# A change to a kernel

A Trainium2 kernel in raw Bass. Each change is traced through the code before it is run; then its result is given, and at the end why.

## The inputs

From the reference program:

~~~python
kernel_name = 'mk_decoder_postln_d1_seqx_r8_e7f242'
~~~

The reference program's inputs, by name, type and shape:

~~~text
x: float32 [32, 128, 128]
ctx_1024: float32 [32, 77, 128]
L0_attn_Wq: float32 [128, 128]
L0_attn_bq: float32 [128]
L0_attn_Wk: float32 [128, 128]
L0_attn_bk: float32 [128]
L0_attn_Wv: float32 [128, 128]
L0_attn_bv: float32 [128]
L0_attn_Wo: float32 [128, 128]
L0_attn_bo: float32 [128]
L0_xattn_W_Q: float32 [16, 128, 64]
L0_xattn_W_K: float32 [16, 128, 64]
L0_xattn_W_V: float32 [16, 128, 64]
L0_xattn_W_O: float32 [1024, 128]
L0_ffn_Wr: float32 [128, 8]
L0_ffn_W1: float32 [8, 128, 512]
L0_ffn_b1: float32 [8, 512]
L0_ffn_W2: float32 [8, 512, 128]
L0_ffn_b2: float32 [8, 128]
~~~

## The kernel

This version passes the check below. Parts that the changes do not touch are left out, as marked.

~~~python
from collections import namedtuple
from contextlib import ExitStack
import concourse.bass as bass
from concourse import mybir
ALU = mybir.AluOpType
ACT = mybir.ActivationFunctionType
AX = mybir.AxisListType
F32 = mybir.dt.float32
F32R = mybir.dt.float32r
BF16 = mybir.dt.bfloat16
I32 = mybir.dt.int32
P = 128
B = 32
PAIRS = B // 2
KEYS = 77
HEADS = 16
DK = 64
HK = HEADS * KEYS
CH = -(-HK // P)
HKP = CH * P
# ... lines 21 to 26 stand in the diff
ROW = P + E
RING_BANKS = 4
# ... lines 29 to 82 left out
TOKENS = B * P
TOPK = max(4, -(-2 * TOKENS // E))
SB = TOPK // P
# ... lines 86 to 90 left out
ROUNDS = 15
# ... lines 92 to 106 left out
def fills_before(at, name):
    bank = bank_of(at, name)
# ... lines 109 to 120 left out
def wait(eng, sem, count):
    if isinstance(count, int) and count <= 0:
        return
    eng.wait_ge(sem, count)
def wait_apart(eng, sem, count, passed):
    wait(eng, sem, count)
    if not isinstance(count, int):
        eng.sem_inc(passed, 1)
def attention_steps(eng, step):
    def at(p, first, nth, turn=None):
# ... lines 131 to 138 left out
def decoder_layer(nc, x, ctx_1024, ctx_rest, WqWkWo, Wv, bqkv, bo, W_Q, W_K, W_V, W_O, Wr, W1, b1, W2, b2, out):
    ctx = ExitStack()
    with ctx:
        def sb(name, shape, dt=F32):
            return ctx.enter_context(nc.sbuf_tensor(name, shape, dt))
        def sem(name):
            return ctx.enter_context(nc.semaphore(name))
        PS = ctx.enter_context(nc.psum_tensor("PS", [P, 8, 512], F32))
        ring = [PS[:, 3 + k, :] for k in range(RING_BANKS)]
        small = PS[:, 7, :]
        ident = sb("ident", [P, P])
        ones = sb("ones", [P, P])
        mhalf = sb("mhalf", [P, 2])
        wv = sb("wv", [P, P])
        brow = sb("brow", [1, P + E * P])
        bcol = sb("bcol", [P, 3])
# ... lines 155 to 164 stand in the diff
            halves = [part(f"heads_{k}", [P, 2 * HEADS, P], F32R) for k in ("hi", "lo")]
            cT = [part(f"cT_{k}", [P, 4 * KEYS], F32R) for k in ("hi", "lo")]
            cmain = [part(f"cmain_{k}", [P, 2, 2 * KEYS_MAIN], F32R) for k in ("hi", "lo")]
            VOeven = part("VOeven", [P, 2 * HKP])
# ... lines 169 to 179 stand in the diff
        cin = sb("cin", [P, 4 * KEYS])
        crin = sb("crin", [P, REST])
# ... lines 182 to 200 left out
        hid = shared3[:, 0:FC * TOPK].rearrange("p (c t) -> p c t", c=FC)
# ... lines 202 to 221 left out
        x2T = sb("x2T", [P, 2, P])
# ... lines 223 to 229 left out
        count = sb("count", [P, 2, 3 + 4], BF16)
        group = sb("group", [P, P], BF16)
        groupi = sb("groupi", [P, P], I32)
        passed = sb("passed", [P, 3 + 4])
# ... lines 234 to 239 left out
        thr8 = sb("thr8", [E, E])
        thrb = sb("thrb", [P, E])
        before = sb("before", [P, P], BF16)
# ... lines 243 to 249 left out
        sloti = sb("sloti", [P, E, B], I32)
        slotlo = sb("slotlo", [P, E, B], I32)
        slothi = sb("slothi", [P, E, B], I32)
        iota = sb("iota", [P, P], I32)
# ... lines 254 to 256 left out
        hot8 = sb("hot8", [P, B, SB], BF16)
        tokens = sb("tokens", [P, B, SB, 2], BF16)
        idx = sb("idx", [P, E, SB], I32)
        zeros = sb("zeros", [P, 2 * P])
        stf = sb("stf", [P, B, 6])
        mvf = sb("mvf", [P, B, 2])
# ... lines 263 to 268 stand in the diff
        wv_in = sem("wv_in")
        small_in = sem("small_in")
# ... lines 271 to 316 left out
        w1_in = sem("w1_in")
        w2_in = sem("w2_in")
# ... lines 319 to 327 stand in the diff
        summed = sem("summed")
        thr8_done = sem("thr8_done")
        thrb_full = sem("thrb_full")
# ... lines 331 to 336 left out
        gathered = [[sem(f"gathered{b}_{h}") for h in range(SB)] for b in range(3)]
        xeT_full = sem("xeT_full")
        xeT_done = sem("xeT_done")
        hid_full = sem("hid_full")
        hid_done = sem("hid_done")
        ye_full = sem("ye_full")
        ye_added = sem("ye_added")
        ye_done = sem("ye_done")
        cleared = sem("cleared")
        scattered = [sem(f"scattered{k}") for k in range(2)]
        fin_x = sem("fin_x")
        landed_in = [sem(f"landed_in{c}") for c in range(B // 4)]
        landed_added = sem("landed_added")
# ... lines 350 to 354 left out
        fin_pool = sem("fin_pool")
# ... lines 356 to 362 stand in the diff
        def ring_wait_free(eng, at, name):
            wait(eng, free[bank_of(at, name)], fills_before(at, name))
        def ring_wait_full(eng, at, name):
            wait(eng, full[bank_of(at, name)], fills_before(at, name) + 1)
# ... lines 367 to 372 stand in the diff
        FOLD = SETUP.index(("fold", 0))
# ... lines 374 to 379 left out
        def setup_copy(k, copy):
            kind, g = SETUP[k]
# ... lines 382 to 404 left out
        def halves_of(at, name, copy):
            kind, u = name
# ... lines 407 to 412 left out
        def rest_half(name):
            kind, u = name
# ... lines 415 to 417 left out
        def _(sp):
# ... lines 419 to 421 left out
            for k, w in enumerate((W_Q, W_K)):
                sp.dma_start(wheadsT[:, k, :, :], w).then_inc(heads_in[k], 16)
            sp.dma_start(wv[:, :], Wv).then_inc(wv_in, 16)
            sp.dma_start(wheadsT[:, 2, :, :], W_V).then_inc(heads_in[2], 16)
            sp.dma_start(won[:, :, :], W_O).then_inc(wo_in, 16)
# ... lines 427 to 455 left out
            def load_rest(at, q, odd, stores):
# ... lines 457 to 459 left out
                to = VO[odd]
# ... lines 461 to 467 stand in the diff
                tab = table.rearrange("(t q e) d -> q t e d", e=2, t=P)
                sp.dma_start(tab[q, :, :, 0:P], x2[parity][:, :, :]).then_inc(stored[parity], 16)
            def step(at):
# ... lines 471 to 485 left out
                if runs("cross", first):
# ... lines 487 to 507 stand in the diff
                    if e:
                        sp.wait_ge(landed_added, B // 4 * (e - 1) + c + 1)
                    sp.dma_start(landed[:, 4 * c:4 * c + 4, :], rows[:, 4 * c:4 * c + 4, :]).then_inc(landed_in[c], 16)
            for c in range(B // 4):
                sp.wait_ge(fin_done, sum(by_act(k) for k in range(c + 1)))
# ... lines 513 to 515 left out
                sp.dma_start(out[:, 4 * c:4 * c + 4, :],
                             fin[:, 4 * c:4 * c + 4, :]).then_inc(out_done, 16)
# ... lines 518 to 526 stand in the diff
        def _(pool):
            pool.memset(ident[:, :], 0.0).then_inc(consts, 1)
            pool.memset(ones[:, :], 1.0).then_inc(consts, 1)
# ... lines 530 to 533 left out
            pool.iota(iota[:, :], [[1, P]], base=0, channel_multiplier=0).then_inc(consts, 1)
            pool.iota(iotab[:, :], [[1, B]], base=0, channel_multiplier=0).then_inc(consts, 1)
            pool.iota(iotap[:, :], [[1, 1]], base=0, channel_multiplier=B).then_inc(consts, 1)
            pool.memset(three[:, 3:4], 0).then_inc(consts, 1)
            pool.iota(three[:, 0:3], [[1, 3]], base=1, channel_multiplier=0).then_inc(consts, 1)
            pool.iota(shifts[:, 0:LEFTS], [[-2, LEFTS]], base=answer_shift(0), channel_multiplier=0).then_inc(consts, 1)
            pool.iota(shifts[:, LEFTS:ROUNDS], [[2, ROUNDS - LEFTS]], base=-answer_shift(LEFTS),
                      channel_multiplier=0).then_inc(consts, 1)
            pool.memset(count[:, :, 3:7], float(TOPK)).then_inc(consts, 1)
            pool.iota(groupi[:, :], [[1, P]], base=0, channel_multiplier=E - 1).then_inc(consts, 1)
# ... lines 544 to 554 left out
            def step(at):
# ... lines 556 to 565 left out
                def main_keys():
                    if parity == 0:
                        wait_apart(pool, ct_lo, nth + 2, passed_pool)
                    if first == 0:
                        ring_wait_full(pool, at, ("VO first", 3))
# ... lines 571 to 599 left out
            def gather(e, first=0, end=SB):
                pool.wait_ge(idx_done, e + 1)
                if e == 0:
                    pool.wait_ge(gates_stored, 16)
                    for k in range(2):
                        pool.wait_ge(stored[k], 16 * PAIRS // 2)
                if e >= 3:
                    pool.wait_ge(ye_done, 2 * (e - 2))
                for h in range(first, end):
                    pool.indirect_dma_start(xg[:, e % 3, h, :], None, table,
                                            bass.IndirectOffsetOnAxis(ap=idx[:, e, h:h + 1], axis=0)
# ... lines 611 to 639 stand in the diff
            for c in range(B // 4):
# ... lines 641 to 643 left out
                pool.tensor_tensor(rsf[:, 4 * c:4 * c + 4], vef[:, 4 * c:4 * c + 4],
                                   mhalf[:, 0:1].to_broadcast([P, 4]), ALU.pow).then_inc(fin_rstd, 1)
# ... lines 646 to 648 left out
        def _(act):
            act.dma_start(brow[:, 0:P], bo.rearrange("(a n) -> a n", a=1)).then_inc(small_in, 16)
            act.dma_start(bcol[:, :], bqkv).then_inc(small_in, 16)
            act.dma_start(wr[:, :], Wr).then_inc(route_in, 16)
            act.dma_start(b1T[:, :], b1).then_inc(route_in, 16)
            act.dma_start(brow[:, P:P + E * P], b2.rearrange("(a e) d -> a (e d)", a=1)).then_inc(route_in, 16)
            def set_up(dst, src, scale):
                if isinstance(dst, tuple):
                    dst = dst[0]
                act.activation(dst, src, ACT.Copy, scale=scale).then_inc(setup_act, 1)
# ... lines 659 to 663 left out
            def copy(at, name, dst, src):
                ring_wait_full(act, at, name)
                act.activation(dst, src, ACT.Copy).then_inc(free[bank_of(at, name)], 1)
            def step(at):
                p, first, nth, turn = at
                parity, phase = first % 2, first % PHASES
                def bank(name):
                    return ring[bank_of(at, name)]
# ... lines 672 to 682 left out
                def copy_half(name, src, dst, last):
                    if not last:
                        ring_wait_full(act, at, name)
# ... lines 686 to 695 left out
                def x1_transposed():
                    wait(act, self_full, 4 * (p + 1) + 4)
                    act.activation(x1T[:, :, :].rearrange("p e t -> p (e t)"), small[:, 0:2 * P],
                                   ACT.Copy).then_inc(self_free, 1)
# ... lines 700 to 711 left out
                def queries_copy():
                    ring_wait_full(act, at, "QK")
                    if first == -1:
                        act.wait_ge(bq_done, 1)
                    act.activation(qT[:, :, :].rearrange("p e t -> p (e t)"), bank("QK")[:, 0:2 * P], ACT.Identity,
                                   bias=bq[:, 0:1], scale=SELF_SCALE)
                    act.activation(kT[:, :, :].rearrange("p e t -> p (e t)"), bank("QK")[:, 2 * P:4 * P], ACT.Identity,
                                   bias=bcol[:, 1:2]).then_inc(free[bank_of(at, "QK")], 1)
                def own_values_copy():
                    copy(at, "V", vs[:, :, :].rearrange("p e t -> p (e t)"), bank("V")[:, 0:2 * P])
                def rest_keys(n):
                    wait(act, cr_in, 16 * n)
                    act.activation(crest[0][:, :], crin[:, :], ACT.Copy).then_inc(cr_hi, 1)
# ... lines 725 to 753 left out
                if runs("ahead", first):
                    wait(act, c_in, 16 * (nth + 2))
                    act.activation(cT[0][:, :], cin[:, :], ACT.Copy).then_inc(ct_hi, 1)
# ... lines 757 to 770 left out
                    self_pT()
# ... lines 772 to 778 stand in the diff
                    heads_copy(mine[3:6])
# ... lines 780 to 795 left out
                if first == PAIRS - 1:
# ... lines 797 to 799 left out
            act.activation(bq[:, :], bcol[:, 0:1], ACT.Copy, scale=SELF_SCALE).then_inc(bq_done, 1)
# ... lines 801 to 823 stand in the diff
                    act.activation(fin[:, b, :], fin[:, b, :], ACT.Identity, bias=nmf[:, b:b + 1],
                                   scale=rsf[:, b:b + 1]).then_inc(fin_done, 1)
        @block.vector
        def _(dve):
            dve.wait_ge(consts, 9)
            for r in range(ROUNDS + 1):
                shift = max(2 * (ROUNDS - 1 - r), 0)
# ... lines 831 to 842 left out
            dve.tensor_scalar(group[:, :], groupi[:, :], 0.0, None, ALU.is_equal).then_inc(group_done, 1)
            def set_up(dst, src, scale):
                if isinstance(dst, tuple):
                    dve.scalar_tensor_tensor(out=dst[1], in0=src, scalar=scale, in1=dst[0].bitcast(F32),
                                             op0=ALU.mult, op1=ALU.subtract).then_inc(setup_dve, 1)
# ... lines 848 to 857 left out
            def link(i):
                links[0] += 1
                i.then_inc(chain, 1)
                dve.wait_ge(chain, links[0])
# ... lines 862 to 865 left out
            def gates_divided(a, z):
# ... lines 867 to 869 left out
                dve.tensor_tensor(gates[:, a:z, :], gates[:, a:z, :], grcp[:, a:z].unsqueeze(2).to_broadcast([P, z - a, E]),
                                  ALU.mult).then_inc(gates_done, 1)
            def step(at):
                p, first, nth, turn = at
                parity, phase = first % 2, first % PHASES
                def second_norm(q, e, par, earlier):
                    wait(dve, rstd2, 2 * q + e + 1)
                    wait(dve, stored[par], 16 * earlier)
                    dve.tensor_scalar(x2[par][:, e, :], r2[:, e, :], mv2[:, e, 0:1], rs2[:, e:e + 1],
                                      ALU.subtract, ALU.mult).then_inc(x2_done, 1)
# ... lines 880 to 929 left out
                def copy(name, dst, src):
                    ring_wait_full(dve, at, name)
                    dve.tensor_copy(dst, src).then_inc(free[bank_of(at, name)], 1)
# ... lines 933 to 1006 left out
                if first == PAIRS - 1:
                    ring_wait_copied(dve, At(PAIRS - 2, PAIRS - 2, None, None), "LG")
# ... lines 1009 to 1015 left out
            ring_wait_copied(dve, At(PAIRS, PAIRS, PAIRS // 2, None), "LG")
            gates_shifted(B - 4, B)
            gates_divided(B - 4, B)
# ... lines 1019 to 1024 stand in the diff
                    i = dve.tensor_scalar(above[:, j, :], gatesT[:, :], now[:, j:j + 1].bitcast(F32), None,
                                          ALU.is_ge, ALU.add, accum_out=count[:, r % 2, j:j + 1])
# ... lines 1027 to 1036 stand in the diff
                    scalar=shifts[:, r:r + 1], in1=nextpat[:, :],
                    op0=ALU.logical_shift_left if r < LEFTS else ALU.logical_shift_right, op1=ALU.bitwise_xor))
# ... lines 1039 to 1045 stand in the diff
                dve.tensor_tensor(taken[:, a:z, 0, :], g[:, a:z, :], t[:, a:z, :], ALU.is_gt)
# ... lines 1047 to 1053 stand in the diff
                link(dve.tensor_tensor_scan(totals[:, part], keep[:, :, :].rearrange("p n b -> p (n b)")[:, part],
                                            whole, 0.0, ALU.mult, ALU.add))
                link(dve.tensor_tensor(slot2[:, a:z, :, :].rearrange(flat), earlier, totals[:, part], ALU.add))
                link(dve.scalar_tensor_tensor(out=slot[:, a:z, :, :].rearrange(flat),
                                              in0=slot2[:, a:z, :, :].rearrange(flat), scalar=-NONE,
                                              in1=taken[:, a:z, :, :].rearrange(flat), op0=ALU.add, op1=ALU.mult))
                link(dve.scalar_tensor_tensor(out=sloti[:, a:z, :], in0=slot[:, a:z, 0, :], scalar=NONE,
# ... lines 1061 to 1063 left out
            def one_hots(e):
# ... lines 1065 to 1070 left out
                dve.tensor_scalar(tokens[:, :, :, 1], hot8[:, :, :], pcol[:, 0:1], None, ALU.mult).then_inc(tokens_done, 1)
                for q in range(4):
                    b = B // 4 * q
                    dve.tensor_tensor(onehot[:, b:b + B // 4, :], columns.unsqueeze(1).to_broadcast([P, B // 4, P]),
                                      slotlo[:, e, b:b + B // 4].unsqueeze(2).to_broadcast([P, B // 4, P]),
                                      ALU.is_equal).then_inc(onehot_done, 1)
            def make_idx(e):
                dve.wait_ge(list_full, e + 1)
                with nc.allow_low_precision(reason="numbers of tokens are whole and below 2 ** 24"):
# ... lines 1080 to 1086 stand in the diff
                    y = y_bank(e, n // 4, n % 4)
                    dve.tensor_tensor(y, y, b2b[:, e, :], ALU.add).then_inc(ye_added, 1)
                    dve.wait_ge(ye_added, blocks_through(e, n))
                    dve.wait_ge(gathered[e % 3][n], 16 * (e // 3 + 1))
                    dve.tensor_scalar(ye[:, e % 2, n, :], y, xg[:, e % 3, n, P + e:P + e + 1], None,
                                      ALU.mult).then_inc(ye_done, 1)
            def results(e, h):
                if e >= 2:
                    dve.wait_ge(scattered[e % 2], 16 * SB * (e // 2))
                dve.wait_ge(ye_full, 2 * e + h + 1)
                y = PS[:, 1 + h, :].rearrange("p (s d) -> p s d", d=P)
                dve.tensor_tensor(y, y, b2b[:, e:e + 1, :].to_broadcast([P, 4, P]), ALU.add).then_inc(ye_added, 1)
                dve.wait_ge(ye_added, 2 * e + h + 1)
                for s in range(4 * h, 4 * h + 4):
                    dve.wait_ge(gathered[e % 3][s], 16 * (e // 3 + 1))
# ... lines 1102 to 1110 stand in the diff
                        dve.wait_ge(landed_added, B // 4 * (e - 1) + c + 1)
                    dve.tensor_tensor(fin[:, 4 * c:4 * c + 4, :], fin[:, 4 * c:4 * c + 4, :],
                                      landed[:, 4 * c:4 * c + 4, :], ALU.add).then_inc(landed_added, 1)
            take(0, 1)
            slots(0, 1)
            one_hots(0)
# ... lines 1117 to 1150 stand in the diff
                    i = dve.bn_stats(stf[:, b, :], fin[:, b, :])
                link(i)
                for b in range(4 * c, 4 * c + 4):
                    i = dve.bn_aggr(mvf[:, b, :], stf[:, b, :])
                link(i)
                dve.tensor_scalar(vef[:, 4 * c:4 * c + 4], mvf[:, 4 * c:4 * c + 4, 1:2].rearrange("p b a -> p (b a)"), EPS,
                                  None, ALU.add).then_inc(fin_var, 1)
# ... lines 1158 to 1165 left out
        def _(pe):
# ... lines 1167 to 1172 left out
            def set_up_unit(k):
                kind, g = SETUP[k]
                for earlier in range(k - 1, -1, -1):
                    if SETUP_BANK[earlier] == SETUP_BANK[k]:
                        setup_wait_copied(pe, earlier)
                        break
                bank = PS[:, SETUP_BANK[k], :]
# ... lines 1180 to 1198 left out
            def step(at):
# ... lines 1200 to 1216 left out
                def values(name):
                    kind, u = name
# ... lines 1219 to 1222 left out
                def rest_values(name):
                    kind, u = name
# ... lines 1225 to 1233 left out
                def cross_pT(q, e):
                    wait(pe, pn_done, 2 * q + e + 1)
                    for g, (a, b) in enumerate(GROUPS):
                        name = ("P2T", e, g)
                        bank = unit(name)
# ... lines 1239 to 1242 left out
                def cross_out(e, par):
                    name = ("AV2", e)
                    bank = unit(name)
# ... lines 1246 to 1253 left out
                def router():
                    bank = unit("LG")
# ... lines 1256 to 1275 left out
                def project_queries():
                    bank = unit("QK")
# ... lines 1278 to 1284 left out
                def project_values():
                    bank = unit("V")
# ... lines 1287 to 1364 left out
                if post:
                    wait(pe, x2_done, 2 * (p - 1) + 2)
                    bank = unit("x2T")
# ... lines 1368 to 1395 left out
            for k in range(RING_BANKS):
# ... lines 1397 to 1425 stand in the diff
                    pe.wait_ge(idx_done, e)
                for b in range(B):
                    if b % (B // 4) == 0:
# ... lines 1429 to 1434 stand in the diff
                    pe.wait_ge(xeT_done, 2 * (e - 1) + h + 1)
                for s in range(4):
                    pe.wait_ge(gathered[e % 3][4 * h + s], 16 * (e // 3 + 1))
                    i = pe.transpose(PS[:, 3 + h, s * P:(s + 1) * P], xg[:, e % 3, 4 * h + s, 0:P], ident[:, :])
                i.then_inc(xeT_full, 1)
# ... lines 1440 to 1497 stand in the diff
    x = a["x"].reshape(PAIRS, 2, P, P)
    heads = {name: a[f"L0_xattn_{name}"].reshape(HEADS // 2, 2, P, DK).transpose(1, 3, 0, 2).reshape(P, HEADS // 2, P)
             for name in ("W_Q", "W_K", "W_V")}
    return {
        "x": _np.stack([x.transpose(0, 2, 1, 3), x.transpose(0, 3, 1, 2)], axis=2),
        "ctx_1024": a["ctx_1024"].reshape(B // 4, 4, KEYS, P).transpose(0, 3, 1, 2).reshape(B // 4, P, 4 * KEYS),
        "ctx_rest": a["ctx_1024"][:, KEYS_MAIN:, :].reshape(PAIRS // PHASES, 2 * PHASES, KEYS_REST, P).transpose(
# ... lines 1505 to 1534 left out
~~~

## The check

Each version is built for the chip and then run in the instruction-level simulator with its race detector on. The run must end, and the outputs must be finite and agree with the reference within bounds. A version can fail by a data race, a semaphore race, a deadlock, NaN or inf, wrong values, a read of memory that it has not written, or a refusal by the build. The simulator fills memory that was never written with NaN and refuses most reads of bytes that still belong to an earlier tile.

## Change 1, to the kernel above

~~~diff
--- before.py
+++ after.py
@@ -21,6 +21,10 @@
 E = 8
 F = 512
 FC = F // P
+LISTED = E - 1
+DENSE = E - 1
+GROUPS_OF_FOUR = B // 4
+IN_ROUTING = 6
 EPS = 1e-5
 SELF_SCALE = -1.0 / 8.0
 CROSS_SCALE = 1.0 / 8.0
@@ -155,10 +159,12 @@
         bq = sb("bq", [P, 1])
         shared1 = sb("shared1", [P, 3 * SB * ROW])
         xg = shared1[:, :].rearrange("p (b s n) -> p b s n", b=3, s=SB)
-        won = sb("won", [P, HEADS // 2, P])
+        with ExitStack() as set_up_only:
+            won = set_up_only.enter_context(nc.sbuf_tensor("won", [P, HEADS // 2, P], F32))
+            wheadsT = set_up_only.enter_context(nc.sbuf_tensor("wheadsT", [P, 3, HEADS // 2, P], F32))
+        xall = sb("xall", [P, B, P])
         wT = sb("wT", [P, 3, P])
         wvo = sb("wvo", [P, 2, P])
-        wheadsT = sb("wheadsT", [P, 3, HEADS // 2, P])
         with ExitStack() as attention:
             def part(name, shape, dt=F32):
                 return attention.enter_context(nc.sbuf_tensor(name, shape, dt))
@@ -169,11 +175,11 @@
         MT = [t[:, 0:HEADS, :] for t in halves]
         NN = [t[:, HEADS:2 * HEADS, :] for t in halves]
         fin = sb("fin", [P, B, P])
-        w1 = sb("w1", [P, E, F])
-        w2 = sb("w2", [P, E, FC, P])
+        w1 = sb("w1", [P, LISTED, F])
+        w2 = sb("w2", [P, LISTED, FC, P])
+        b2b = sb("b2b", [P, E, P])
         wr = sb("wr", [P, E])
         b1T = sb("b1T", [P, E * FC])
-        b2b = sb("b2b", [P, E, P])
         xboth = [sb(f"xboth{k}", [P, 2, 2, P]) for k in range(2)]
         xin = [t[:, 0, :, :] for t in xboth]
         xT = [t[:, 1, :, :] for t in xboth]
@@ -263,6 +269,9 @@
         vef = sb("vef", [P, B])
         rsf = sb("rsf", [P, B])
         nmf = sb("nmf", [P, B])
+        w1d = sb("w1d", [P, F])
+        w2d = sb("w2d", [P, FC, P])
+        weight = sb("weight", [P, B])
         self_in = sem("self_in")
         heads_in = [sem(f"heads_in{k}") for k in range(3)]
         wo_in = sem("wo_in")
@@ -319,9 +328,14 @@
         g_sub = sem("g_sub")
         g_exp = sem("g_exp")
         gates_done = sem("gates_done")
+        wd_in = sem("wd_in")
+        dense_full = sem("dense_full")
+        dense_out = sem("dense_out")
+        dense_added = sem("dense_added")
         late_full = sem("late_full")
         group_done = sem("group_done")
         late_done = sem("late_done")
+        columns_done = sem("columns_done")
         gates_stored = sem("gates_stored")
         gatesT_full = sem("gatesT_full")
         counted = sem("counted")
@@ -356,7 +370,7 @@
         fin_dve = sem("fin_dve")
         out_done = sem("out_done")
         table = nc.dram_tensor("table", [TOKENS, ROW], F32, kind="Internal").ap()
-        spread = [nc.dram_tensor(f"spread{e}", [TOKENS, P], F32, kind="Internal").ap() for e in range(E)]
+        spread = [nc.dram_tensor(f"spread{e}", [TOKENS, P], F32, kind="Internal").ap() for e in range(LISTED)]
         rest = nc.dram_tensor("rest", [PAIRS // PHASES, 2 * PHASES, HEADS, KEYS_REST, P], F32, kind="Internal").ap()
         rest_pairs = rest.rearrange("r (q e) (c h) k d -> (r q) (h k) e c d", e=2, c=2)
         to_clear = [t.rearrange("(q p e) d -> q p (e d)", q=PAIRS, p=P) for t in spread]
@@ -367,6 +381,9 @@
         def ring_wait_copied(eng, at, name):
             wait(eng, free[bank_of(at, name)], fills_before(at, name) + 1)
         HID_BANKS = (5, 6)
+        def hidden_before(e):
+            return FC * IN_ROUTING + 2 * FC * e + FC * sum(e > k for k in TAIL)
+        TAIL = {1: IN_ROUTING, 2: IN_ROUTING + 1}
         CONSTS = 21
         SETUP = [("M", g) for g in range(4)] + [("fold", 0)] + [("N", g) for g in range(4)]
         SETUP_BANK = [0, 1, 2, 0, 1, 2, 0, 1, 2]
@@ -461,7 +478,7 @@
                 for e in range(2):
                     sp.dma_start(to[0:REST, e, 8:10, :], rest_pairs[q][:, e, :, :]).then_inc(rest_in[odd], 16)
             def clear(q):
-                for e in range(E):
+                for e in range(LISTED):
                     sp.dma_start(to_clear[e][q], zeros[:, :]).then_inc(cleared, 16)
             def store(q, parity):
                 wait_apart(sp, x2_done, 2 * q + 2, passed_sp)
@@ -487,21 +504,24 @@
                     clear(p)
                 if runs("post", first):
                     store(p - 1, 1 - parity)
+                if first == PAIRS - 3:
+                    sp.dma_start(w1d[:, :], W1[:, DENSE, :]).then_inc(wd_in, 16)
+                    sp.dma_start(w2d[:, :, :], W2[:, DENSE, :, :]).then_inc(wd_in, 16)
                 if runs("rest 1", first):
                     store_rest(at, 0)
                 if runs("rest 2", first):
                     store_rest(at, 1)
             sp.wait_ge(consts, 18)
             attention_steps(sp, step)
-            sp.dma_start(w1[:, :, :], W1).then_inc(w1_in, 16)
-            sp.dma_start(w2[:, :, :, :], W2).then_inc(w2_in, 16)
+            sp.dma_start(w1[:, :, :], W1[:, 0:LISTED, :]).then_inc(w1_in, 16)
+            sp.dma_start(w2[:, :, :, :], W2[:, 0:LISTED, :, :]).then_inc(w2_in, 16)
             for k in range(2):
                 sp.wait_ge(stored[k], 16 * PAIRS // 2)
             sp.wait_ge(gates_done, 2)
             by_token = table.rearrange("(t b) d -> t b d", t=P)
             sp.dma_start(by_token[:, :, P:ROW], gates[:, :, :]).then_inc(gates_stored, 16)
             sp.dma_start(fin[:, :, :], by_token[:, :, 0:P]).then_inc(fin_x, 16)
-            for e in range(E):
+            for e in range(LISTED):
                 sp.wait_ge(scattered[e % 2], 16 * SB * (e // 2 + 1))
                 rows = spread[e].rearrange("(t b) d -> t b d", t=P)
                 for c in range(B // 4):
@@ -518,9 +538,9 @@
             sp.wait_ge(gates_stored, 16)
             sp.wait_ge(out_done, 16 * (B // 4))
         def blocks_through(e, n):
-            return 2 * e + 1 + (n if e == E - 1 else n // 4)
+            return 2 * e + 1 + (n if e == LISTED - 1 else n // 4)
         def y_bank(e, h, s):
-            if e == E - 1:
+            if e == LISTED - 1:
                 return PS[:, (1, 2, 3, 4)[s], h * P:(h + 1) * P]
             return PS[:, 1 + h, s * P:(s + 1) * P]
         @block.gpsimd
@@ -611,29 +631,29 @@
                                             ).then_inc(gathered[e % 3][h], 16)
             def scatter(e):
                 if e == 0:
-                    pool.wait_ge(cleared, 16 * E * PAIRS)
+                    pool.wait_ge(cleared, 16 * LISTED * PAIRS)
                 for h in range(SB):
                     pool.wait_ge(ye_done, blocks_through(e, h))
                     pool.indirect_dma_start(spread[e], bass.IndirectOffsetOnAxis(ap=idx[:, e, h:h + 1], axis=0),
                                             ye[:, e % 2, h, :], None).then_inc(scattered[e % 2], 16)
             gather(0)
             gather(1)
-            for e in range(E):
-                if e + 2 < E - 1:
+            for e in range(LISTED):
+                if e + 2 < LISTED - 1:
                     gather(e + 2)
-                elif e + 2 == E - 1:
-                    gather(E - 1, 0, SB - 2)
+                elif e + 2 == LISTED - 1:
+                    gather(LISTED - 1, 0, SB - 2)
                 scatter(e)
-                if e + 2 == E - 1:
-                    gather(E - 1, SB - 2, SB)
+                if e + 2 == LISTED - 1:
+                    gather(LISTED - 1, SB - 2, SB)
             def fin_last_batch(c):
                 pool.wait_ge(fin_rstd, c + 1)
                 b = 4 * c + 3
                 pool.tensor_scalar(fin[:, b, :], fin[:, b, :], mvf[:, b, 0:1], rsf[:, b:b + 1],
                                    ALU.subtract, ALU.mult).then_inc(fin_pool, 1)
             def add_last(c):
-                pool.wait_ge(landed_added, B // 4 * (E - 1))
-                pool.wait_ge(landed_in[c], 16 * E)
+                pool.wait_ge(landed_added, B // 4 * (LISTED - 1))
+                pool.wait_ge(landed_in[c], 16 * LISTED)
                 pool.tensor_tensor(fin[:, 4 * c:4 * c + 4, :], fin[:, 4 * c:4 * c + 4, :],
                                    landed[:, 4 * c:4 * c + 4, :], ALU.add).then_inc(last_by_pool, 1)
             add_last(LAST_BY_POOL[0])
@@ -772,7 +792,9 @@
                 if cross:
                     cross_pT(0)
                 if post:
-                    copy(at, "x2T", x2T[:, :, :].rearrange("p e t -> p (e t)"), bank("x2T")[:, 0:2 * P])
+                    ring_wait_full(act, at, "x2T")
+                    act.activation(x2T[:, :, :].rearrange("p e t -> p (e t)"), bank("x2T")[:, 0:2 * P], ACT.Copy)
+                    copy(at, "x2T", xall[:, bass.ds(2 * (p - 1), 2), :].rearrange("p e t -> p (e t)"), bank("x2T")[:, 0:2 * P])
                 if cross:
                     cross_exp(1)
                 if heads:
@@ -801,23 +823,40 @@
             attention_steps(act, step)
             act.wait_ge(g_sub, 2)
             act.activation(gates[:, B - 4:B, :], gates[:, B - 4:B, :], ACT.Exp).then_inc(g_exp, 1)
-            act.wait_ge(late_full, 2)
-            act.activation(b2b[:, :, :].rearrange("p (a b) d -> p a (b d)", a=2), PS[:, 5:7, :],
+            act.wait_ge(late_full, 1)
+            act.activation(b2b[:, :, :].rearrange("p (a b) d -> p a (b d)", a=2), PS[:, 3:5, :],
                            ACT.Copy).then_inc(late_done, 1)
             def copy_rows(e, h):
                 act.wait_ge(xeT_full, 2 * e + h + 1)
                 act.activation(xeT[:, 512 * h:512 * h + 512], PS[:, 3 + h, :], ACT.Copy).then_inc(xeT_done, 1)
-            for e in range(E):
+            def gelu(k, h, c, bias):
+                act.wait_ge(hid_full, k + 1)
+                act.activation(hid[:, c, 512 * h:512 * h + 512], PS[:, HID_BANKS[k % len(HID_BANKS)], :], ACT.Gelu,
+                               bias=b1T[:, bias:bias + 1]).then_inc(hid_done, 1)
+            def dense_copy(g, h):
+                act.wait_ge(dense_full, g + 1)
+                act.activation(xall[:, 4 * g:4 * g + 4, :].rearrange("p b d -> p (b d)"), PS[:, 1 + h, :],
+                               ACT.Copy).then_inc(dense_out, 1)
+            for g in range(IN_ROUTING + 1):
+                if g < IN_ROUTING:
+                    for c in range(FC):
+                        gelu(FC * g + c, g % 2, c, FC * DENSE + c)
+                if g:
+                    dense_copy(g - 1, (g - 1) % 2)
+            for e in range(LISTED):
                 copy_rows(e, 0)
-                if 0 < e < E - 1:
+                if 0 < e < LISTED - 1:
                     copy_rows(e, 1)
                 for n in range(2 * FC):
                     h, c = divmod(n, FC)
-                    if e in (0, E - 1) and n == FC:
+                    if e in (0, LISTED - 1) and n == FC:
                         copy_rows(e, 1)
-                    act.wait_ge(hid_full, 2 * FC * e + n + 1)
-                    act.activation(hid[:, c, 512 * h:512 * h + 512], PS[:, HID_BANKS[(2 * FC * e + n) % len(HID_BANKS)], :], ACT.Gelu,
-                                   bias=b1T[:, FC * e + c:FC * e + c + 1]).then_inc(hid_done, 1)
+                    if n == FC and e - 1 in TAIL:
+                        dense_copy(TAIL[e - 1], 1)
+                    gelu(hidden_before(e) + n, h, c, FC * e + c)
+                if e in TAIL:
+                    for c in range(FC):
+                        gelu(hidden_before(e) + 2 * FC + c, 1, c, FC * DENSE + c)
             for c in range(B // 4):
                 act.wait_ge(fin_shifted, c + 1)
                 for b in range(4 * c, 4 * c + by_act(c)):
@@ -1019,6 +1058,7 @@
             dve.wait_ge(gatesT_full, 1)
             link(dve.tensor_copy(gatesT[:, :], PS[:, 0, 0:2 * P]))
             columns = PS[:, 0, 2 * P:3 * P].bitcast(I32)
+            dve.tensor_copy(columns, iota[:, :]).then_inc(columns_done, 1)
             for r in range(ROUNDS):
                 now = pattern[:, 0, :] if r == 0 else cand[:, r % 2, :]
                 for j in range(3):
@@ -1027,10 +1067,8 @@
                 i.then_inc(counted, 1)
                 dve.tensor_tensor(nextpat[:, :], pattern[:, r + 1, :], now[:, 3:4].to_broadcast([P, 4]),
                                   ALU.bitwise_xor)
-                if r == 0:
-                    link(dve.tensor_copy(columns, iota[:, :]))
                 dve.wait_ge(summed, r + 1)
-                link(dve.tensor_scalar(passed[:, :], PS[:, 1, 0:7], float(TOPK), None, ALU.is_ge, ALU.add,
+                link(dve.tensor_scalar(passed[:, :], PS[:, 0, 3 * P:3 * P + 7], float(TOPK), None, ALU.is_ge, ALU.add,
                                        accum_out=npassed[:, :]))
                 link(dve.scalar_tensor_tensor(
                     out=cand[:, (r + 1) % 2, :], in0=npassed[:, :].bitcast(I32).to_broadcast([P, 4]),
@@ -1039,7 +1077,7 @@
             dve.tensor_scalar(thr8[:, :], ident[0:E, 0:E], cand[0:E, ROUNDS % 2, 3:4].bitcast(F32), None,
                               ALU.mult).then_inc(thr8_done, 1)
             dve.wait_ge(thrb_full, 1)
-            link(dve.tensor_copy(thrb[:, :], PS[:, 1, 8:8 + E]))
+            link(dve.tensor_copy(thrb[:, :], PS[:, 0, 3 * P + 8:3 * P + 8 + E]))
             g = gates[:, :, :].rearrange("p b e -> p e b")
             t = thrb[:, :].unsqueeze(2).to_broadcast([P, E, B])
             def take(a, z):
@@ -1047,7 +1085,7 @@
                 dve.tensor_tensor(taken[:, a:z, 1, :], g[:, a:z, :], t[:, a:z, :], ALU.is_equal).then_inc(taken_done, 1)
             def slots(a, z):
                 dve.wait_ge(prefix_full, 1 if a == 0 else 2)
-                earlier, whole = [PS[:, 4, 2 * B * k:2 * B * (k + 1)] if a == 0 else PS[:, 2 + k, 2 * B * a:2 * B * z]
+                earlier, whole = [PS[:, 4, 2 * B * k:2 * B * (k + 1)] if a == 0 else PS[:, 3 + k, 2 * B * a:2 * B * z]
                                   for k in range(2)]
                 flat = "p e a b -> p (e a b)"
                 part = slice(2 * B * a, 2 * B * z)
@@ -1080,7 +1118,7 @@
                     dve.tensor_reduce(idx[:, e, :], PS[:, 7, 0:2 * SB].rearrange("p (s a) -> p s a", a=2), AX.X,
                                       ALU.add).then_inc(idx_done, 1)
             def last_results():
-                e = E - 1
+                e = LISTED - 1
                 dve.wait_ge(scattered[e % 2], 16 * SB * (e // 2))
                 for n in range(SB):
                     dve.wait_ge(ye_full, blocks_through(e, n))
@@ -1102,9 +1140,26 @@
                 dve.tensor_tensor(ye[:, e % 2, 4 * h:4 * h + 4, :], y,
                                   xg[:, e % 3, 4 * h:4 * h + 4, P + e:P + e + 1].to_broadcast([P, 4, P]),
                                   ALU.mult).then_inc(ye_done, 1)
+            added = [0]
+            def dense_add(g, landed_before):
+                if g == 0:
+                    dve.wait_ge(fin_x, 16)
+                    dve.wait_ge(late_done, 1)
+                dve.wait_ge(dense_out, g + 1)
+                if landed_before:
+                    dve.wait_ge(landed_added, landed_before)
+                four = xall[:, 4 * g:4 * g + 4, :]
+                link(dve.tensor_tensor(four, four, b2b[:, DENSE:DENSE + 1, :].to_broadcast([P, 4, P]), ALU.add))
+                for b in range(4 * g, 4 * g + 4):
+                    i = dve.scalar_tensor_tensor(out=fin[:, b, :], in0=xall[:, b, :], scalar=weight[:, b:b + 1],
+                                                 in1=fin[:, b, :], op0=ALU.mult, op1=ALU.add)
+                i.then_inc(dense_added, 1)
+                added[0] += 1
             def add_landed(e, first, last):
                 if e == 0 and first == 0:
                     dve.wait_ge(fin_x, 16)
+                if added[0]:
+                    dve.wait_ge(dense_added, added[0])
                 for c in range(first, last):
                     dve.wait_ge(landed_in[c], 16 * (e + 1))
                     if e:
@@ -1117,34 +1172,41 @@
             take(1, E)
             make_idx(0)
             slots(1, E)
+            link(dve.scalar_tensor_tensor(out=weight[:, :], in0=sloti[:, DENSE, :], scalar=float(TOPK),
+                                          in1=g[:, DENSE, :], op0=ALU.is_lt, op1=ALU.mult))
             for e in range(1, 3):
                 one_hots(e)
                 make_idx(e)
-            for e in range(E - 1):
-                if e + 3 < E:
+            for e in range(LISTED - 1):
+                if e + 3 < LISTED:
                     one_hots(e + 3)
                 results(e, 0)
-                if e + 3 < E:
+                if e + 3 < LISTED:
                     make_idx(e + 3)
                 if e >= 2:
                     add_landed(e - 2, 0, B // 8)
                 results(e, 1)
                 if e >= 2:
                     add_landed(e - 2, B // 8, B // 4)
-            add_landed(E - 3, 0, B // 4)
+                if e < 2:
+                    for k in range(IN_ROUTING // 2 * e, IN_ROUTING // 2 * (e + 1)):
+                        dense_add(k, 0)
+                if e - 1 in TAIL:
+                    dense_add(TAIL[e - 1], B // 4 * (e - 1))
+            add_landed(LISTED - 3, 0, B // 4)
             last_results()
-            add_landed(E - 2, 0, B // 4)
+            add_landed(LISTED - 2, 0, B // 4)
             def fin_shift(c):
                 dve.wait_ge(fin_rstd, c + 1)
                 dve.scalar_tensor_tensor(out=nmf[:, 4 * c:4 * c + 4],
                                          in0=mvf[:, 4 * c:4 * c + 4, 0:1].rearrange("p b a -> p (b a)"), scalar=-1.0,
                                          in1=rsf[:, 4 * c:4 * c + 4], op0=ALU.mult, op1=ALU.mult).then_inc(fin_shifted, 1)
-            dve.wait_ge(landed_added, B // 4 * (E - 1))
+            dve.wait_ge(landed_added, B // 4 * (LISTED - 1))
             for c in range(B // 4):
                 if c in LAST_BY_POOL:
                     dve.wait_ge(last_by_pool, LAST_BY_POOL.index(c) + 1)
                 else:
-                    dve.wait_ge(landed_in[c], 16 * E)
+                    dve.wait_ge(landed_in[c], 16 * LISTED)
                     link(dve.tensor_tensor(fin[:, 4 * c:4 * c + 4, :], fin[:, 4 * c:4 * c + 4, :],
                                            landed[:, 4 * c:4 * c + 4, :], ALU.add))
                 for b in range(4 * c, 4 * c + 4):
@@ -1397,29 +1459,64 @@
                 n = sum(runs(stage, q) for q in range(-2, PAIRS + 1) for j, (_, stage) in enumerate(UNITS[q % PHASES])
                         if j % RING_BANKS == k)
                 pe.wait_ge(free[k], n)
+            def dense_hidden(k, g, h, c):
+                if k >= len(HID_BANKS):
+                    pe.wait_ge(hid_done, k - len(HID_BANKS) + 1)
+                pe.matmul(PS[:, HID_BANKS[k % len(HID_BANKS)], :], w1d[:, c * P:(c + 1) * P],
+                          xall[:, 4 * g:4 * g + 4, :].rearrange("p b t -> p (b t)"), start=True, stop=True).then_inc(hid_full, 1)
+            def dense_result(k, g, h, s):
+                if s == 0:
+                    pe.wait_ge(hid_done, k)
+                    if g >= 2:
+                        pe.wait_ge(dense_out, g - 1)
+                for c in range(FC):
+                    i = pe.matmul(PS[:, 1 + h, s * P:(s + 1) * P], hid[:, c, 512 * h + s * P:512 * h + (s + 1) * P],
+                                  w2d[:, c, :], start=(c == 0), stop=(c == FC - 1))
+                if s == 3:
+                    i.then_inc(dense_full, 1)
+            done_so_far = [0]
+            def dense(n):
+                for k in range(done_so_far[0], done_so_far[0] + n):
+                    g, j = divmod(k - FC, 2 * FC)
+                    if k < FC:
+                        dense_hidden(k, 0, 0, k)
+                    elif g == IN_ROUTING - 1:
+                        dense_result(FC * (g + 1), g, g % 2, j)
+                    elif j % 2 == 0:
+                        dense_hidden(FC * (g + 1) + j // 2, g + 1, (g + 1) % 2, j // 2)
+                    else:
+                        dense_result(FC * (g + 1), g, g % 2, j // 2)
+                done_so_far[0] += n
             pe.wait_ge(consts, CONSTS)
+            for r in range(2):
+                i = pe.matmul(PS[:, 3 + r, :], ones[0:1, :], brow[0:1, P + 512 * r:P + 512 * (r + 1)], start=True, stop=True)
+            i.then_inc(late_full, 1)
             pe.wait_ge(gates_done, 2)
             for g in range(2):
                 i = pe.transpose(PS[:, 0, g * P:(g + 1) * P],
                                  gates[:, B // 2 * g:B // 2 * (g + 1), :].rearrange("p b e -> p (b e)"), ident[:, :])
             i.then_inc(gatesT_full, 1)
+            pe.wait_ge(wd_in, 16 * 2)
+            dense(2)
             pe.wait_ge(group_done, 1)
+            pe.wait_ge(columns_done, 1)
             for r in range(ROUNDS):
                 pe.wait_ge(counted, r + 1)
-                pe.matmul(PS[:, 1, 0:7], group[:, :], count[:, r % 2, :], start=True, stop=True).then_inc(summed, 1)
-                if r < 2:
-                    pe.matmul(PS[:, 5 + r, :], ones[0:1, :], brow[0:1, P + 512 * r:P + 512 * (r + 1)],
-                              start=True, stop=True).then_inc(late_full, 1)
+                pe.matmul(PS[:, 0, 3 * P:3 * P + 7], group[:, :], count[:, r % 2, :], start=True, stop=True).then_inc(summed, 1)
+                if r < ROUNDS - 1:
+                    dense(2)
             pe.wait_ge(thr8_done, 1)
-            pe.matmul(PS[:, 1, 8:8 + E], ones[0:E, :], thr8[:, :], start=True, stop=True).then_inc(thrb_full, 1)
+            pe.matmul(PS[:, 0, 3 * P + 8:3 * P + 8 + E], ones[0:E, :], thr8[:, :], start=True, stop=True).then_inc(thrb_full, 1)
+            pe.wait_ge(late_done, 1)
             def prefix(a, z):
                 pe.wait_ge(taken_done, 1 if a == 0 else 2)
                 t = taken[:, a:z, :, :].rearrange("p e a b -> p (e a b)")
-                earlier, whole = [PS[:, 4, 2 * B * k:2 * B * (k + 1)] if a == 0 else PS[:, 2 + k, 2 * B * a:2 * B * z]
+                earlier, whole = [PS[:, 4, 2 * B * k:2 * B * (k + 1)] if a == 0 else PS[:, 3 + k, 2 * B * a:2 * B * z]
                                   for k in range(2)]
                 pe.matmul(earlier, before[:, :], t, start=True, stop=True)
                 pe.matmul(whole, onesb[:, :], t, start=True, stop=True).then_inc(prefix_full, 1)
             prefix(0, 1)
+            dense(4)
             def make_list(e):
                 pe.wait_ge(tokens_done, e + 1)
                 if e:
@@ -1429,6 +1526,8 @@
                         pe.wait_ge(onehot_done, 4 * e + b // (B // 4) + 1)
                     i = pe.matmul(PS[:, 7, 0:2 * SB], onehot[:, b, :], tokens[:, b, :, :].rearrange("p s a -> p (s a)"),
                                   start=(b == 0), stop=(b == B - 1))
+                    if e < 2 and b in (B // 4 - 1, 3 * B // 4 - 1):
+                        dense(1)
                 i.then_inc(list_full, 1)
             def transpose_rows(e, h):
                 if e:
@@ -1440,58 +1539,69 @@
             def hidden(e, h):
                 pe.wait_ge(xeT_done, 2 * e + h + 1)
                 for c in range(FC):
-                    k = 2 * FC * e + FC * h + c
-                    if k >= len(HID_BANKS):
-                        pe.wait_ge(hid_done, k - len(HID_BANKS) + 1)
+                    k = hidden_before(e) + FC * h + c
+                    pe.wait_ge(hid_done, k - len(HID_BANKS) + 1)
                     pe.matmul(PS[:, HID_BANKS[k % len(HID_BANKS)], :], w1[:, e, c * P:(c + 1) * P], xeT[:, 512 * h:512 * h + 512],
                               start=True, stop=True).then_inc(hid_full, 1)
             def second_layer(e, h):
-                if e < E - 1:
-                    pe.wait_ge(hid_done, 2 * FC * e + FC * (h + 1))
-                if e == E - 1:
+                if e < LISTED - 1:
+                    pe.wait_ge(hid_done, hidden_before(e) + FC * (h + 1))
+                if e == LISTED - 1:
                     pe.wait_ge(ye_done, 2 * e)
                 elif e:
                     pe.wait_ge(ye_done, 2 * (e - 1) + h + 1)
+                if e == 0:
+                    pe.wait_ge(dense_out, IN_ROUTING - 1 + h)
+                if e - 1 in TAIL and h:
+                    pe.wait_ge(dense_out, TAIL[e - 1] + 1)
                 for s in range(4):
-                    if e == E - 1 and h:
+                    if e == LISTED - 1 and h:
                         pe.wait_ge(ye_done, blocks_through(e, s))
-                    if e == E - 1 and s == 2:
+                    if e == LISTED - 1 and s == 2:
                         pe.wait_ge(xeT_done, 2 * (e + 1))
                     for c in range(FC):
-                        if e == E - 1 and s == 0:
-                            pe.wait_ge(hid_done, 2 * FC * e + FC * h + c + 1)
+                        if e == LISTED - 1 and s == 0:
+                            pe.wait_ge(hid_done, hidden_before(e) + FC * h + c + 1)
                         i = pe.matmul(y_bank(e, h, s), hid[:, c, (4 * h + s) * P:(4 * h + s + 1) * P],
                                       w2[:, e, c, :], start=(c == 0), stop=(c == FC - 1))
-                    if e == E - 1:
+                    if e == LISTED - 1:
                         i.then_inc(ye_full, 1)
-                if e < E - 1:
+                if e < LISTED - 1:
                     i.then_inc(ye_full, 1)
             make_list(0)
             prefix(1, E)
+            dense(7)
             make_list(1)
-            pe.wait_ge(late_done, 1)
+            dense(FC * 2 * IN_ROUTING - done_so_far[0])
             pe.wait_ge(w1_in, 16)
             pe.wait_ge(w2_in, 16)
             transpose_rows(0, 0)
-            for e in range(E):
+            for e in range(LISTED):
                 hidden(e, 0)
                 if e == 0:
                     transpose_rows(0, 1)
                     make_list(2)
-                if e < E - 1:
+                if e - 1 in TAIL:
+                    pe.wait_ge(ye_done, 2 * e)
+                    for s in range(4):
+                        dense_result(hidden_before(e), TAIL[e - 1], 1, s)
+                if e < LISTED - 1:
                     hidden(e, 1)
                     second_layer(e, 0)
                 else:
                     transpose_rows(e, 1)
                     second_layer(e, 0)
                     hidden(e, 1)
-                if e + 1 < E:
+                if e + 1 < LISTED:
                     transpose_rows(e + 1, 0)
-                if e + 1 < E - 1:
+                if e + 1 < LISTED - 1:
                     transpose_rows(e + 1, 1)
-                if e + 3 < E:
+                if e + 3 < LISTED:
                     make_list(e + 3)
                 second_layer(e, 1)
+                if e in TAIL:
+                    for c in range(FC):
+                        dense_hidden(hidden_before(e) + 2 * FC + c, TAIL[e], 1, c)
 def laid_out(inputs):
     import numpy as _np
     a = {name: _np.asarray(value) for name, value in inputs.items()}
~~~

### Trace

1. Hunks in order.
 - Constants: LISTED=7, DENSE=7, GROUPS_OF_FOUR, IN_ROUTING=6.
 - `won` and `wheadsT` go into a scope that closes; `xall` follows on those bytes.
 - `w1`, `w2` shrink to 7 experts; `b2b` moves before `wr`.
 - New `w1d`, `w2d`, `weight`; new semaphores `wd_in`, `dense_full`, `dense_out`, `dense_added`, `columns_done`; `spread` has 7 tensors.
 - `hidden_before` and `TAIL={1:6,2:7}`.
 - SP: clears 7 tables, loads `w1d`/`w2d` at `first == PAIRS - 3`.
 - Pool: loop bounds become LISTED.
 - ACT: second x2T copy into `xall`; `b2b` from banks 3,4; dense gelus and copies.
 - DVE: `columns` copied earlier; counts and thresholds move to bank 0; prefix goes to banks 3,4; `weight`; `dense_add`.
 - PE: dense matmuls interleaved with routing; tails after experts 1 and 2.

2. Space. `won` 8·128·4=4096 B plus `wheadsT` 12288 B equals `xall` 32·128·4=16384 B. After the attention scope, `fin`+`w1`+`w2` was 3·16384=49152; now 16384+14336+14336+4096 (`b2b`)=49152, so `wr` keeps its place. At the tail, `w1d`+`w2d` add 4096 B, equal to the `b2b` that left, and `weight` adds 128 B. Net growth is 128 B; the total cannot be formed.

3. Does `xall` overwrite set-up weights still being read? ACT writes it after `ring_wait_full(act, at, "x2T")`, incremented by PE work that depends on VO, hence on the N set-up units. The Trainium skill's TensorE page states that matmuls start and complete in program order, so printed set-up reads by PE are finished. The set-up bodies are left out.

4. `x2T` loses its own increment: the first activation has none, the second increments `free`. The PSUM page calls ScalarE's queue strict FIFO, so the increment on the second covers the first. The index `bass.ds(2 * (p - 1), 2)` matches `tab[q]` with rows `(t q e)`, and `(t b)` with b=2q+e. The last post, p=16, writes 30 and 31. PE waits every `free[k]` at its final count before dense reads.

5. `b2b` now lies over attention parts. ACT writes it after `late_full`, which PE raises after the `free[k]` waits, behind all its attention reads. `w2` now starts 2048 B lower, inside `halves`; SP first waits for the last `x2_done`, downstream of those reads. Readers of `b2b`: `results(0,0)` follows `ye_full`, which follows PE's `late_done` wait; `dense_add(0)` waits `late_done` itself.

6. Is the `w1d` load issued exactly once? That depends on whether 13 is a straight-line label in `attention_steps`, whose body is left out. PE's `wait_ge(wd_in, 32)` would hang if it never ran. Nothing printed shows that; this remains unsettled.

7. Bank 0: gatesT in 0:256, `columns` 256:384, counts 384:391, thresholds 392:400. PE waits `columns_done` before round 0, and each later round waits `counted`, which follows the linked read of `passed`. `start=True` clears bits, not data, so `columns` survives. The DVE's later read of `columns` follows `summed`, which follows `columns_done`. After `thrb`, no printed PE write touches bank 0.

8. Prefix: `slots(0,1)` reads bank 4 at 0:128, and `prefix(1,E)` now writes bank 4 at 64:512. Collision? `make_list(0)` stands between and waits `tokens_done` 1, raised by `one_hots(0)` after the linked reads in `slots(0,1)`. Next, `transpose_rows(0,0)` writes bank 3 while `slots(1,E)` may read it; `make_list(1)` waits `tokens_done` 2, raised after `slots(1,E)`. Ordered. Late results in banks 3,4 are protected by `pe.wait_ge(late_done, 1)` before `prefix(0,1)`.

9. Dense count: 2 + 14·2 + 4 + 2 + 7 + 2 = 45, then `dense(3)` reaches 48. k=0..3 are hidden group 0; k=4 gives hidden 4; k=5 gives result (4,0,0,0), waiting `hid_done` 4. k=43 is the result of g=4, s=3; k=44..47 are the four results of g=5. Hidden indices run 0..23, matching `hidden_before(0)`=24.

10. Hid reuse: the gelu for k=8 writes half 0, which results of g=0 read. It waits `hid_full` 9, raised after those results on PE. Bank 1+g%2 reuse: g=2 waits `dense_out` 1. ACT runs gelus of g, then the copy of g−1; PE finishes result g−1 without needing any gelu beyond that group. No cycle. Whether `shared3` under `hid` is also used by routing buffers is left out.

11. Handover: `second_layer(0,0)` waits `dense_out` 5 (g=4, bank 1), and h=1 waits 6 (g=5, bank 2). Both right.

12. Tails: `hidden_before` gives 24, 32, 44, 56, 64, 72, 80. The e=1 tail uses 40..43 after `second_layer(1,1)`; its gelus overwrite half 1 only after `hid_full` 41. At e=2, PE issues hidden 44..47, waits `ye_done` 4 (bank 2 read by `results(1,1)`), and `dense_result(44,6,1,s)` waits `hid_done` 44. ACT's `dense_copy(6,1)` at n=4 precedes the gelu of `hidden(2,1)`, which PE issues after the result. `second_layer(2,1)` waits `dense_out` 7. `results(1,1)` needs only earlier PE work, so no cycle. e=3 repeats with `ye_done` 6 and `dense_out` 8.

13. `fin`: `dense_add` 0..2 at e=0 and 3..5 at e=1 come before any landing; group 6 waits `landed_added` 8, already reached by `add_landed(0)`, and group 7 waits 16. Later landings wait `dense_added`. Pool waits 8·6=48, reached by `add_landed(5)`. The in-place bias add is linked before the weighted adds.

14. `weight`: `sloti` is written through `link`; untaken entries get NONE, whose value is not printed. As `slothi` is compared for 8 columns it would need to be at least 1024, and surplus ties are at least TOPK. Gates are per token partition, and `xall` after the copy is [token, b, d], so shapes agree. All operands start at partition 0.

15. Last listed expert e=6: `last_results` waits `scattered[0]` at 384 (e=0,2,4: three times 8·16). `gathered[0]` at 48 matches gathers 0,3,6. `gather(6)` waits `ye_done` 8, freeing the buffer of e=3. `cleared` is 16·7·16. Lists run 0..6. All agree.

16. Weighing: no fault follows from printed lines. The riskiest new access is `prefix(1,E)` writing bank 4 over the columns `slots(0,1)` reads, closed by `pe.wait_ge(tokens_done, e + 1)` in `make_list(0)`. Residual doubt is the label PAIRS−3 and the contents of `shared3`. The forecast is a pass.

Verdict before the run: it passes the check (chance of passing: 80 in 100).

### Result

The version passed the check. It also gave the right result on a Trainium2 chip.

## Why change 1 passed

A near version read memory that it had not written, or went out of bounds:

~~~text
RuntimeError: Attempt to read data for sbuf tensor wr (id: 29) accessed memory that's potentially conflicting with
  - VOeven (line 170, 
~~~

From that version to this one:

~~~diff
--- before.py
+++ after.py
@@ -178,7 +178,7 @@
         w1 = sb("w1", [P, LISTED, F])
         w2 = sb("w2", [P, LISTED, FC, P])
+        b2b = sb("b2b", [P, E, P])
         wr = sb("wr", [P, E])
         b1T = sb("b1T", [P, E * FC])
-        b2b = sb("b2b", [P, E, P])
         xboth = [sb(f"xboth{k}", [P, 2, 2, P]) for k in range(2)]
         xin = [t[:, 0, :, :] for t in xboth]
~~~

The place that could most easily break is the address of `wr`. ACT loads it with `act.dma_start(wr[:, :], Wr)` before the attention steps, and a `route_in` semaphore covers that load, so its bytes must not belong to an attention part.

From the start of the attention scope, and assuming no padding, the two `halves` end at 32768 B and `cT` at 35232 B. `cmain` adds 32·KEYS_MAIN, at most 2464 B, and `VOeven` adds 10240 B. `VOeven` therefore ends between 45472 and 47936 B.

`fin`, `w1` and `w2` reuse this space. With eight experts they filled 49152 B, which put `wr` past `VOeven` in the earlier kernel. With `LISTED` they fill 45056 B, inside `VOeven`. Putting `b2b` (4096 B) ahead of `wr` restores 49152.

The near version lacked that order, and its message names a read of `wr` conflicting with `VOeven`. `b2b` may lie there because ACT writes it only after `late_full`, which PE raises after its final `free[k]` waits.

The rule comes from the code and the message: a tensor filled early must not share bytes with a scope still in use. The chip run of this version was right. The near version on a chip: not run.

The trace in hindsight. The forecast was right. Step 2 decided it with the sum 49152 and "`wr` keeps its place"; step 5 closed the late write of `b2b`. Neither said that `VOeven` would lie under `wr` otherwise, and step 16 ranked a bank 4 access as riskiest instead.

Step 10 is false in "PE finishes result g−1 without needing any gelu beyond that group". For g−1=0, `dense_hidden` 7 precedes the result for s=3 and waits `hid_done` 6, so two gelus of group 1 are needed. ACT runs those before the copy, so there is still no cycle.

Steps 6, 10 and 14 left doubts on unprinted lines: the PAIRS−3 step, the contents of `shared3`, and NONE. The passing run settles them for the tested inputs.

To carry over. When tensors that reuse a closed scope's space shrink, recompute where each following tensor starts, and check that any one loaded early still lies past every part in use; a tensor written only after the scope's last use may fill the gap.
